# A change to a kernel

A Trainium2 kernel in Tile for eight cores. Each change is traced through the code before it is run; then its result is given, and at the end why.

## The inputs

From the reference program:

~~~python
kernel_name = 'mk_conv_preact_d2_conv_nchw64_r2_4a0ae2'
~~~

The reference program's inputs, by name, type and shape, before any split over the cores:

~~~text
x: bfloat16 [16, 32, 112, 112]
L1_conv_gn1_w: bfloat16 [32]
L1_conv_gn1_b: bfloat16 [32]
L1_conv_conv1_w: bfloat16 [32, 33, 3, 3]
L1_conv_conv1_b: bfloat16 [32]
L1_conv_gn2_w: bfloat16 [32]
L1_conv_gn2_b: bfloat16 [32]
L1_conv_conv2_w: bfloat16 [32, 33, 3, 3]
L1_conv_conv2_b: bfloat16 [32]
L1_conv_gn3_w: bfloat16 [32]
L1_conv_gn3_b: bfloat16 [32]
~~~

## The kernel

This version passes the check below.

~~~python
import numpy as np
import ml_dtypes
from concourse import mybir
import concourse.bass as bass
from concourse.replica_groups import get_dma_mask_from_physical
from concourse.libnrt import logical_to_physical_core_id, PhysicalAddress
F32 = mybir.dt.float32
BF = mybir.dt.bfloat16
ALU = mybir.AluOpType
AF = mybir.ActivationFunctionType
EPS = 1e-5
STEPS = 6
DT = 1.0 / STEPS
ACT_BANKS = (0, 1, 2)
DVE_BANKS = (3, 4, 5, 6)
NPIX = 112 * 112
EB = 8
def input_shard_spec():
    return {"x": (("core_a", "core_b", "hbm"), None, None, None)}
def _consts():
    n = 112
    k = np.arange(n)[:, None].astype(np.float64)
    m = np.arange(n)[None, :].astype(np.float64)
    d = np.cos(np.pi * (2.0 * m + 1.0) * k / (2.0 * n))
    s = np.full((n, 1), np.sqrt(2.0 / n))
    s[0, 0] = np.sqrt(1.0 / n)
    dct_t = (s * d).T
    ch = np.arange(128) % 32
    same = (ch[:, None] == ch[None, :]).astype(np.float32)
    g = np.concatenate([0.25 * same, same / (n * n), 0.25 * same * len(DVE_BANKS) / 7], axis=1).astype(np.float32)
    rep = (np.arange(32)[:, None] == ch[None, :]).astype(np.float32)
    sel = np.zeros((9, 3, 128), np.float32)
    for v in range(3):
        for t in (0, 1, 2):
            sel[3 * t, v, 0] = 1.0
            sel[3 * t + 2, v, 1] = 1.0
        if v == 1:
            sel[0:3, v, 2] = 1.0
            sel[0, v, 3] = -1.0
            sel[2, v, 4] = -1.0
        if v == 2:
            sel[6:9, v, 5] = 1.0
            sel[6, v, 6] = -1.0
            sel[8, v, 7] = -1.0
    ind = np.zeros((8, 6, 120), np.float32)
    for st in range(6):
        t = -st / STEPS
        ind[0, st, 0:8:2] = t
        ind[1, st, 1:8:2] = t
        e = ind[:, st, 8:]
        e[2, :] = t
        e[5, :] = t
        for r in (0, 3, 6):
            e[r, 0] = t
        for r in (1, 4, 7):
            e[r, 111] = t
    bf = ml_dtypes.bfloat16
    return dct_t.astype(bf), g, same.astype(bf), rep.astype(bf), sel.reshape(9, 384).astype(bf), ind.reshape(8, 720).astype(bf)
def kernel(tc, ins, outs):
    nc = tc.nc
    x, out = ins["x"], outs[0]
    PE, V, S, G = nc.tensor, nc.vector, nc.scalar, nc.gpsimd
    c_dct, c_g, c_same, c_rep, c_sel, c_ind = _consts()
    land = nc.dram_tensor("land", [16, 32, 112, 112], BF)
    with tc.sbuf_pool(name="sb", bufs=1) as sb, \
            tc.sbuf_pool(name="sm", bufs=4) as sm, \
            tc.psum_pool(name="psa", bufs=3) as psa, \
            tc.psum_pool(name="psb", bufs=3) as psb, \
            tc.psum_pool(name="pqa", bufs=1) as pqa, \
            tc.psum_pool(name="pqb", bufs=1) as pqb:
        ps, pq = (psa, psb), (pqa, pqb)
        d_dct = nc.inline_tensor(c_dct, name="c_dct")
        d_g = nc.inline_tensor(c_g, name="c_g")
        d_same = nc.inline_tensor(c_same, name="c_same")
        d_rep = nc.inline_tensor(c_rep, name="c_rep")
        d_sel = nc.inline_tensor(c_sel, name="c_sel")
        d_ind = nc.inline_tensor(c_ind, name="c_ind")
        dct = sb.tile([112, 112], BF, name="dct")
        gm = sb.tile([128, 384], F32, name="gm")
        same = sb.tile([128, 128], BF, name="same")
        rep = sb.tile([32, 128], BF, name="rep")
        sel = sb.tile([9, 3, 128], BF, name="sel")
        ind = sb.tile([128, 6, 120], BF, name="ind")
        wraw = [sb.tile([32, 33, 9], BF, name="wraw%d" % i) for i in range(2)]
        par = sb.tile([32, 6], BF, name="par")
        xh = [sb.tile([112, 32, 112], BF, name="xh%d" % i) for i in range(2)]
        xc = [sb.tile([128, 28, 112], BF, name="xc%d" % i) for i in range(2)]
        epst = sb.tile([128, 1], F32, name="epst")
        V.memset(epst[:], EPS)
        zero = sb.tile([128, 1], F32, name="zero")
        V.memset(zero[:], 0.0)
        warm = sb.tile([128, 1], F32, name="warm")
        S.activation(warm[:], epst[:], AF.Sqrt, bias=zero[:])
        G.memset(ind[:], 0.0)
        def load_x(i):
            nc.sync.dma_start(out=xh[i][:], in_=x[i].rearrange("c h w -> h c w"))
            for p in range(4):
                nc.sync.dma_start(out=xc[i][32 * p:32 * p + 32],
                                  in_=x[i].rearrange("c (i p) w -> p c i w", p=4)[p])
        nc.sync.dma_start(out=dct[:], in_=d_dct[:, :])
        load_x(0)
        nc.sync.dma_start(out=gm[:], in_=d_g[:, :])
        nc.sync.dma_start(out=same[:], in_=d_same[:, :])
        nc.sync.dma_start(out=rep[:], in_=d_rep[:, :])
        for j in range(2):
            nc.sync.dma_start(out=wraw[j][:].rearrange("o i t -> o (i t)"),
                              in_=ins["L1_conv_conv%d_w" % (j + 1)][:, :, :, :].rearrange("o i a b -> o (i a b)"))
        for j in range(3):
            nc.gpsimd.dma_start(out=par[:, 2 * j:2 * j + 1],
                                in_=ins["L1_conv_gn%d_w" % (j + 1)][:].rearrange("(c o) -> c o", o=1))
            nc.gpsimd.dma_start(out=par[:, 2 * j + 1:2 * j + 2],
                                in_=ins["L1_conv_gn%d_b" % (j + 1)][:].rearrange("(c o) -> c o", o=1))
        load_x(1)
        nc.sync.dma_start(out=sel[:].rearrange("a b c -> a (b c)"), in_=d_sel[:, :])
        nc.sync.dma_start(out=ind[0:8].rearrange("a b c -> a (b c)"), in_=d_ind[:, :])
        wb, wcor = [], []
        pp = sb.tile([128, 6], F32, name="pp")
        aw = sb.tile([128, 2], F32, name="aw")
        nbw = sb.tile([128, 2], F32, name="nbw")
        sg = sb.tile([128, 2], F32, name="sg")
        up = sb.tile([128, 4], F32, name="up")
        bk = sb.tile([128, 6, 2], F32, name="bk")
        def prep_weights():
            pv = pq[0].tile([128, 512], F32, name="pq")
            PE.matmul(pv[:, 0:6], lhsT=rep[:], rhs=par[:], start=True, stop=True)
            V.tensor_copy(pp[:], pv[:, 0:6])
            V.tensor_scalar(sg[:], pp[:, 0:4:2], 0.0, 2.0, op0=ALU.is_ge, op1=ALU.mult)
            V.tensor_scalar(sg[:], sg[:], -1.0, None, op0=ALU.add)
            V.tensor_tensor(aw[:], pp[:, 0:4:2], sg[:], op=ALU.mult)
            V.tensor_scalar(aw[:], aw[:], 1e-18, None, op0=ALU.max)
            V.reciprocal(nbw[:], aw[:])
            V.scalar_tensor_tensor(nbw[:], in0=nbw[:], scalar=-1.0, in1=pp[:, 1:4:2], op0=ALU.mult, op1=ALU.mult)
            V.tensor_scalar(up[:, 0:2], pp[:, 4:6], DT, None, op0=ALU.mult)
            V.tensor_scalar(up[:, 2:4], up[:, 0:2], sg[:, 0:1], None, op0=ALU.mult)
            V.memset(bk[:, 0], 0.0)
            for k in range(1, 6):
                V.tensor_scalar(bk[:, k, 0:1], up[:, 3:4], float(k), None, op0=ALU.mult)
                V.tensor_scalar(bk[:, k, 1:2], up[:, 3:4], 2.0 * k, None, op0=ALU.mult)
            idn = sb.tile([32, 32], BF, name="idn")
            V.tensor_scalar(idn[:], rep[:, 0:32], sg[0:32, 1:2], None, op0=ALU.mult)
            for j in range(2):
                ident = idn[:] if j == 0 else rep[:, 0:32]
                wp = sb.tile([32, 3, 5, 32], BF, name="wp%d" % j)
                G.memset(wp[:], 0.0)
                for dx in range(3):
                    G.tensor_copy(wp[:, dx, 1:4], wraw[j][:, 1:33, dx:9:3].rearrange("o i k -> o k i"))
                pw = pq[0].tile([128, 512], F32, name="pq")
                for dx in range(3):
                    for jj in range(2):
                        PE.matmul(pw[:, (dx * 2 + jj) * 32:(dx * 2 + jj) * 32 + 32],
                                  lhsT=wp[:, dx, 1 - jj:5 - jj, :], rhs=ident, start=True, stop=True)
                w = sb.tile([128, 3 + j, 3, 64], BF, name="wb%d" % j)
                wv = w[:].rearrange("p v a b -> p v (a b)")
                V.tensor_copy(wv[:, 0], pw[:, 0:192])
                V.tensor_copy(wv[0:64, 1], pw[64:128, 0:192])
                V.tensor_copy(wv[64:128, 1], pw[0:64, 0:192])
                if j == 0:
                    V.tensor_copy(wv[:, 2], wv[:, 1])
                    V.memset(w[0:32, 2, :, 0:32], 0.0)
                    V.memset(w[96:128, 2, :, 32:64], 0.0)
                else:
                    V.tensor_copy(wv[:, 2], wv[:, 0])
                    V.memset(w[0:32, 2, :, 0:32], 0.0)
                    V.tensor_copy(wv[:, 3], wv[:, 1])
                    V.memset(w[32:64, 3, :, 32:64], 0.0)
                wb.append(w)
                pt0 = pq[0].tile([128, 512], F32, name="pq")
                PE.matmul(pt0[0:9, 0:32], lhsT=wraw[j][:, 0, :], rhs=ident, start=True, stop=True)
                w0t = sb.tile([9, 32], BF, name="w0t%d" % j)
                V.tensor_copy(w0t[:], pt0[0:9, 0:32])
                pc = pq[0].tile([128, 512], F32, name="pq")
                for v in range(3):
                    PE.matmul(pc[:, 32 * v:32 * v + 32], lhsT=sel[:, v, :], rhs=w0t[:], start=True, stop=True)
                cs = []
                combos = ((0, 0), (2, 1)) if j == 0 else ((0, 0), (1, 0), (0, 2))
                for ci, (a, b) in enumerate(combos):
                    cw = sb.tile([128, 64], BF, name="cw%d%d" % (j, ci))
                    V.tensor_copy(cw[:, 0:32], pc[:, 32 * a:32 * a + 32])
                    V.tensor_copy(cw[:, 32:64], pc[:, 32 * b:32 * b + 32])
                    cs.append(cw)
                wcor.append(cs)
        def flat(ap):
            return ap.rearrange("p a b -> p (a b)")
        def stat_tail(im, tag, st, sa=None, px=None):
            tag += "ab"[im]
            pt = pq[im].tile([128, 512], F32, name="pq") if px is None else px
            pm = pt[:, 448:450]
            opened = px is not None
            def acc(col, n, lhs, rhs, stop):
                nonlocal opened
                for h in (0, 64):
                    PE.matmul(pm[h:h + 64, col:col + n], lhsT=lhs[:, h:h + 64], rhs=rhs, start=not opened, stop=stop,
                              skip_group_check=True)
                opened = True
            if sa is not None:
                n = len(ACT_BANKS)
                acc(0, 2, gm[:, 128:256], sa[:, n - 1:n + 1], False)
                for k in range(n - 1):
                    acc(0, 1, gm[:, 128:256], sa[:, k:k + 1], False)
            with tc.high_priority():
                mv = sm.tile([128, 2], F32, name="mv" + tag)
                V.bn_aggr(mv[:], st[:].rearrange("p a b -> p (a b)"))
                V.scalar_tensor_tensor(mv[:, 1:2], in0=mv[:, 0:1], scalar=mv[:, 0:1], in1=mv[:, 1:2],
                                       op0=ALU.mult, op1=ALU.add)
                acc(0, 2, gm[:, 0:128] if sa is None else gm[:, 256:384], mv[:], True)
                var = sm.tile([128, 4], F32, name="va" + tag)
                V.tensor_copy(var[:, 3:4], pm[:, 0:1])
                m = var[:, 3:4]
                V.scalar_tensor_tensor(var[:, 0:1], in0=m, scalar=m, in1=pm[:, 1:2],
                                       op0=ALU.mult, op1=ALU.subtract, reverse1=True)
                S.activation(var[:, 1:2], var[:, 0:1], AF.Sqrt, bias=epst[:, 0:1])
                V.reciprocal(var[:, 2:3], var[:, 1:2])
            return m, var
        def threshold(im, tag, sd, k, m):
            tau = sm.tile([128, 2], F32, name="tau" + tag + "ab"[im])
            V.scalar_tensor_tensor(tau[:, 0:1], in0=sd, scalar=nbw[:, k:k + 1], in1=m, op0=ALU.mult, op1=ALU.add)
            return tau
        def scale_weights(im, j, r):
            V.tensor_scalar(ws[im][j][:].rearrange("p v a b -> p (v a b)"), wb[j][:].rearrange("p v a b -> p (v a b)"),
                            r, aw[:, j:j + 1], op0=ALU.mult, op1=ALU.mult)
        yb = [sb.tile([128, 28, 112], BF, name="y%d" % i) for i in range(2)]
        x1b = [sb.tile([128, 28, 112], BF, name="x1%d" % i) for i in range(2)]
        hx = [sb.tile([128, 28, 112], BF, name="hx%d" % i) for i in range(2)]
        pb = [sb.tile([128, 28, 112], BF, name="pb%d" % i) for i in range(2)]
        tb = [sb.tile([128, 28, 112], BF, name="tb%d" % i) for i in range(2)]
        Sn = [[sb.tile([128, 28, 116], BF, name="s%d%d" % (i, k)) for k in range(2)] for i in range(2)]
        Tn = [[sb.tile([128, 28, 116], BF, name="t%d%d" % (i, k)) for k in range(2)] for i in range(2)]
        ws = [[sb.tile([128, 3 + j, 3, 64], BF, name="ws%d%d" % (i, j)) for j in range(2)] for i in range(2)]
        for i in range(2):
            for k in range(2):
                G.memset(Sn[i][k][:, :, 0:2], 0.0)
                G.memset(Sn[i][k][:, :, 114:116], 0.0)
        def norm(src, tau, dst, b0, b1, eng):
            d = dst[:, b0:b1, 2:114]
            if eng == "act":
                S.activation(d, src[:, b0:b1], AF.Relu, bias=tau[:, 1:2])
                return
            V.tensor_scalar(d, src[:, b0:b1], tau[:, 0:1], tau[:, 0:1], op0=ALU.max, op1=ALU.subtract)
        def dma(o, i):
            nc.sync.dma_start(out=o, in_=i)
        def early_y(im):
            s, t = Sn[im][0], Tn[im][0]
            G.tensor_copy(t[64:128, 0:1], s[64:128, 27:28])
            for b0, b1 in ((0, 4), (4, EB)):
                G.tensor_copy(t[0:64, b0:b1], s[0:64, b0:b1])
                a = max(b0, 1)
                G.tensor_copy(t[64:128, a:b1], s[64:128, a - 1:b1 - 1])
        def early_h(im):
            s, t = Sn[im][1], Tn[im][1]
            for b0, b1 in ((0, 4), (4, EB)):
                G.tensor_copy(t[64:128, b0:b1], s[64:128, b0:b1])
                G.tensor_copy(t[0:64, b0:b1], s[0:64, b0 + 1:b1 + 1])
        def late_y(im, b0, b1):
            s, t = Sn[im][0], Tn[im][0]
            dma(t[0:64, b0:b1], s[0:64, b0:b1])
            dma(t[64:128, b0:b1], s[64:128, b0 - 1:b1 - 1])
        def late_h(im, b0, b1):
            s, t = Sn[im][1], Tn[im][1]
            dma(t[64:128, b0:b1], s[64:128, b0:b1])
            e = min(b1, 27)
            dma(t[0:64, b0:e], s[0:64, b0 + 1:e + 1])
            if b1 == 28:
                dma(t[0:64, 27:28], s[0:64, 0:1])
        def conv(im, ci, step, st, sa, px=None):
            s, t = Sn[im][ci], Tn[im][ci]
            w = ws[im][ci]
            src = ((t, 1), (s, 0)) if ci == 0 else ((s, 0), (t, 1))
            corr = step > 0
            iN = ind[:, step, 0:8].rearrange("p (a b) -> p a b", b=2)
            iE = ind[:, step, 8:120]
            h = hx[im]
            for b in range(7):
                pt = ps[im].tile([128, 4, 112], F32, name="pt")
                ops = [[], []]
                for hf in range(2):
                    o = pt[64 * hf:64 * hf + 64]
                    seam = None
                    if hf == 0 and b == 0:
                        seam, wv, cv = 0, 2, wcor[ci][1]
                    elif ci == 1 and hf == 1 and b == 6:
                        seam, wv, cv = 3, 3, wcor[ci][2]
                    tl, wn = src[hf]
                    if seam is None:
                        r0, r1 = 0, 4
                    else:
                        r0, r1 = (1, 4) if seam == 0 else (0, 3)
                        for dx in range(3):
                            ops[hf].append((o[:, seam], w[:, wv, dx], tl[:, 4 * b + seam, dx + 1:dx + 113]))
                        if corr:
                            ops[hf].append((o[:, seam], cv[:], iE))
                    for dx in range(3):
                        ops[hf].append((o[:, r0:r1], w[:, wn, dx], tl[:, 4 * b + r0:4 * b + r1, dx + 1:dx + 113]))
                    if corr:
                        ops[hf].append((o[:, r0:r1, 0:112:111], wcor[ci][0][:], iN[:, r0:r1]))
                for q in range(max(len(ops[0]), len(ops[1]))):
                    for hf in range(2):
                        if q < len(ops[hf]):
                            oo, l, r = ops[hf][q]
                            PE.matmul(oo, lhsT=l, rhs=r, start=q == 0, stop=q == len(ops[hf]) - 1,
                                      skip_group_check=True)
                hb = h[:, 4 * b:4 * b + 4]
                if b in ACT_BANKS:
                    k = ACT_BANKS.index(b)
                    S.activation(hb, pt[:], AF.Copy, accum_out=sa[:, k:k + 1])
                    if b == ACT_BANKS[-1]:
                        S.activation(tb[im][:, 0:4 * b + 4], h[:, 0:4 * b + 4], AF.Square,
                                     accum_out=sa[:, k + 1:k + 2])
                else:
                    S.activation(hb, pt[:], AF.Copy)
                    V.bn_stats(st[:, b - DVE_BANKS[0]], flat(hb))
                if px is not None:
                    pr = pb[im][:, 4 * b:4 * b + 4]
                    G.tensor_tensor(pr, yb[im][:, 4 * b:4 * b + 4], hb, op=ALU.mult)
                    for h0 in (0, 64):
                        PE.matmul(px[h0:h0 + 64, 0:448], lhsT=same[:, h0:h0 + 64], rhs=flat(pr), start=b == 0, stop=b == 6,
                                  skip_group_check=True)
        def image(im):
            X = "ab"[im]
            st = sm.tile([128, 7, 6], F32, name="st" + X)
            for b in range(7):
                V.bn_stats(st[:, b], flat(xc[im][:, 4 * b:4 * b + 4]))
            o1 = sb.tile([112, 112, 32], BF, name="o1" + X)
            for g in range(8):
                pt = ps[im].tile([128, 4, 112], F32, name="pt")
                for c in range(4):
                    PE.matmul(pt[0:112, c], lhsT=xh[im][:, 4 * g + c, :], rhs=dct[:],
                              start=True, stop=True, skip_group_check=True)
                S.activation(o1[:, :, 4 * g:4 * g + 4].rearrange("p k c -> p c k"), pt[0:112], AF.Copy)
            m, vs = stat_tail(im, "x", st)
            yield "dct1"
            x1 = x1b[im]
            st = sm.tile([128, 7, 6], F32, name="st" + X)
            for b in range(7):
                pt = ps[im].tile([128, 4, 112], F32, name="pt")
                for k in range(4):
                    i = 4 * b + k
                    PE.matmul(pt[:, k], lhsT=o1[:, 4 * i:4 * i + 4, :], rhs=dct[:],
                              start=True, stop=True, skip_group_check=True)
                if b == 0:
                    V.memset(pt[0:32, 0, 0:1], 0.0)
                xb = flat(x1[:, 4 * b:4 * b + 4])
                V.scalar_tensor_tensor(xb, in0=flat(pt[:]), scalar=vs[:, 2:3],
                                       in1=flat(xc[im][:, 4 * b:4 * b + 4]), op0=ALU.mult, op1=ALU.add)
                V.bn_stats(st[:, b], xb)
            yield "dct2"
            m, vs = stat_tail(im, "y", st)
            v0 = sm.tile([128, 4], F32, name="v0" + X)
            V.tensor_tensor(v0[:, 0:1], vs[:, 2:3], sg[:, 0:1], op=ALU.mult)
            V.scalar_tensor_tensor(v0[:, 1:2], in0=m, scalar=-1.0, in1=v0[:, 0:1], op0=ALU.mult, op1=ALU.mult)
            y = yb[im]
            for b0, b1 in ((14, 28), (0, 14)):
                V.tensor_scalar(y[:, b0:b1], x1[:, b0:b1], v0[:, 0:1], v0[:, 1:2], op0=ALU.mult, op1=ALU.add)
            V.scalar_tensor_tensor(v0[:, 2:3], in0=vs[:, 0:1], scalar=vs[:, 2:3], in1=vs[:, 2:3],
                                   op0=ALU.mult, op1=ALU.mult)
            sd = sm.tile([128, 2], F32, name="sd" + X)
            S.activation(sd[:, 0:1], v0[:, 2:3], AF.Sqrt, bias=epst[:, 0:1])
            m = zero[:]
            vy = v0[:, 2:3]
            yield "y0"
            for step in range(STEPS):
                last = step == STEPS - 1
                with tc.high_priority():
                    V.reciprocal(sd[:, 1:2], sd[:, 0:1])
                    tau = threshold(im, "u", sd[:, 0:1], 0, m)
                    scale_weights(im, 0, sd[:, 1:2])
                    norm(y, tau, Sn[im][0], 27, 28, "dve")
                    norm(y, tau, Sn[im][0], 0, EB, "dve")
                    early_y(im)
                    for b0, b1 in ((EB, 16), (16, 27)):
                        norm(y, tau, Sn[im][0], b0, b1, "dve")
                        late_y(im, b0, b1 if b1 < 27 else 28)
                if last:
                    V.tensor_scalar(tb[im][:], y[:], sg[:, 0:1], None, op0=ALU.mult)
                    G.tensor_tensor(y[:], tb[im][:], x1[:], op=ALU.add)
                yield "norm1"
                st = sm.tile([128, len(DVE_BANKS), 6], F32, name="sv" + X)
                sa = sm.tile([128, 8], F32, name="sa" + X)
                conv(im, 0, step, st, sa)
                yield "conv1"
                m, vs = stat_tail(im, "c", st, sa)
                with tc.high_priority():
                    tau = threshold(im, "c", vs[:, 1:2], 1, m)
                    norm(hx[im], tau, Sn[im][1], 0, EB + 1, "dve")
                    scale_weights(im, 1, vs[:, 2:3])
                    early_h(im)
                    norm(hx[im], tau, Sn[im][1], EB + 1, 17, "dve")
                    late_h(im, EB, 16)
                    norm(hx[im], tau, Sn[im][1], 17, 28, "dve")
                    late_h(im, 16, 28)
                yield "norm2"
                st = sm.tile([128, len(DVE_BANKS), 6], F32, name="sv" + X)
                sa = sm.tile([128, 8], F32, name="sa" + X)
                px = None if last else pq[im].tile([128, 512], F32, name="pq")
                conv(im, 1, step, st, sa, px)
                yield "conv2"
                m, vs = stat_tail(im, "d", st, sa, px)
                u = 0 if last else 2
                sc = sm.tile([128, 2], F32, name="sc" + X)
                V.tensor_tensor(sc[:, 0:1], vs[:, 2:3], up[:, u:u + 1], op=ALU.mult)
                V.scalar_tensor_tensor(sc[:, 1:2], in0=m, scalar=sc[:, 0:1], in1=up[:, u + 1:u + 2],
                                       op0=ALU.mult, op1=ALU.subtract, reverse1=True)
                if not last:
                    sx = sm.tile([128, 4], F32, name="sx" + X)
                    S.activation(flat(pb[im][:, 0:4]), px[:, 0:448], AF.Copy, scale=2.0 / NPIX, accum_out=sx[:, 0:1])
                    V.scalar_tensor_tensor(sx[:, 1:2], in0=m, scalar=bk[:, step, 1:2], in1=sx[:, 0:1],
                                           op0=ALU.mult, op1=ALU.subtract, reverse1=True)
                    V.scalar_tensor_tensor(sx[:, 2:3], in0=vs[:, 0:1], scalar=sc[:, 0:1], in1=sx[:, 1:2],
                                           op0=ALU.mult, op1=ALU.add)
                    V.scalar_tensor_tensor(sx[:, 3:4], in0=sx[:, 2:3], scalar=sc[:, 0:1], in1=vy,
                                           op0=ALU.mult, op1=ALU.add)
                    vy = sx[:, 3:4]
                    sd = sm.tile([128, 2], F32, name="sd" + X)
                    S.activation(sd[:, 0:1], vy, AF.Sqrt, bias=epst[:, 0:1])
                t = tb[im]
                for ck, (b0, b1) in enumerate(((14, 28), (0, 14))):
                    V.tensor_scalar(t[:, b0:b1], hx[im][:, b0:b1], sc[:, 0:1], sc[:, 1:2], op0=ALU.mult, op1=ALU.add)
                    V.tensor_tensor(y[:, b0:b1], y[:, b0:b1], t[:, b0:b1], op=ALU.add)
                m = bk[:, step + 1, 0:1] if not last else None
                yield "end"
        prep_weights()
        a, b = image(0), image(1)
        for _ in range(7):
            next(a)
        pend = [b, a]
        while pend:
            for g in list(pend):
                if next(g, None) is None:
                    pend.remove(g)
        with tc.collective(replica_groups=[list(range(8))], shared_outs=[land[:]], sems=8) as cc:
            for arm in tc.SwitchCoreId([mybir.EngineType.Pool, mybir.EngineType.SP]):
                rank = arm.logical % 8
                tgt = logical_to_physical_core_id(arm.logical - rank, arm.node_id_4)
                pa = PhysicalAddress.from_phys(tgt, node_id=arm.node_id_4)
                if rank == 0:
                    cc.wait_entry_barrier(synchronizes=[land[:]])
                    for s in range(2):
                        for p in range(4):
                            nc.sync.dma_start(out=out[s].rearrange("c (i p) w -> p c i w", p=4)[p],
                                              in_=yb[s][32 * p:32 * p + 32])
                    for r in range(1, 8):
                        src = logical_to_physical_core_id(arm.logical + r, arm.node_id_4)
                        n = bin(get_dma_mask_from_physical(src, tgt)).count("1")
                        cc.wait_inc(cc.sems[r], 2 * n, acquire=[land[2 * r:2 * r + 2]])
                        nc.sync.dma_start(out=out[2 * r:2 * r + 2].rearrange("b c h w -> (b c) (h w)"),
                                          in_=land[2 * r:2 * r + 2].rearrange("b c h w -> (b c) (h w)"))
                else:
                    m = get_dma_mask_from_physical(int(arm) % 128, tgt)
                    bits = [i for i in range(16) if m >> i & 1]
                    n = len(bits) // 4
                    for s in range(2):
                        cc.remote_dma_fused([bass.RemoteDMATransfer(
                            dma_engine_mask=sum(1 << q for q in bits[n * p:n * p + n]),
                            srcs=[yb[s][32 * p:32 * p + 32].rearrange("c i w -> c (i w)")],
                            dsts=[bass.Dst(land[2 * rank + s].rearrange("c (i p) w -> p c i w", p=4)[p],
                                           rid=pa.rid, pnc=pa.pnc, write_sem=cc.sems[rank].sem)],
                            alu_op=bass.HOSTGEN_ALU_COPY) for p in range(4)])
~~~

## The check

Each version is built for the chip and then run in the instruction-level simulator with its race detector on. The run must end, and the outputs must be finite and agree with the reference within bounds. A version can fail by a data race, a semaphore race, a deadlock, NaN or inf, wrong values, a read of memory that it has not written, or a refusal by the build. The simulator fills memory that was never written with NaN and refuses most reads of bytes that still belong to an earlier tile. Tile gives a tile its slot at its first write; tiles of one tag take their slots in the order in which the code first writes them, while other ready work may be reordered; a deadlock over slots is found when the kernel is built.

## Change 1, to the kernel above

~~~diff
--- before.py
+++ after.py
@@ -11,8 +11,10 @@
 EPS = 1e-5
 STEPS = 6
 DT = 1.0 / STEPS
-ACT_BANKS = (0, 1, 2)
-DVE_BANKS = (3, 4, 5, 6)
+ORDER = ((1, 2, 3, 4, 5, 6, 0), (0, 1, 2, 3, 4, 5, 6))
+N_ACT = 3
+N_DVE = 7 - N_ACT
+DVE_PROD = (2, 4)
 NPIX = 112 * 112
 EB = 8
 def input_shard_spec():
@@ -27,7 +29,7 @@
     dct_t = (s * d).T
     ch = np.arange(128) % 32
     same = (ch[:, None] == ch[None, :]).astype(np.float32)
-    g = np.concatenate([0.25 * same, same / (n * n), 0.25 * same * len(DVE_BANKS) / 7], axis=1).astype(np.float32)
+    g = np.concatenate([0.25 * same, same / (n * n), 0.25 * same * N_DVE / 7], axis=1).astype(np.float32)
     rep = (np.arange(32)[:, None] == ch[None, :]).astype(np.float32)
     sel = np.zeros((9, 3, 128), np.float32)
     for v in range(3):
@@ -193,7 +195,7 @@
                               skip_group_check=True)
                 opened = True
             if sa is not None:
-                n = len(ACT_BANKS)
+                n = N_ACT
                 acc(0, 2, gm[:, 128:256], sa[:, n - 1:n + 1], False)
                 for k in range(n - 1):
                     acc(0, 1, gm[:, 128:256], sa[:, k:k + 1], False)
@@ -212,12 +214,14 @@
                 V.reciprocal(var[:, 2:3], var[:, 1:2])
             return m, var
         def threshold(im, tag, sd, k, m):
-            tau = sm.tile([128, 2], F32, name="tau" + tag + "ab"[im])
+            tau = sm.tile([128, 1], F32, name="tau" + tag + "ab"[im])
             V.scalar_tensor_tensor(tau[:, 0:1], in0=sd, scalar=nbw[:, k:k + 1], in1=m, op0=ALU.mult, op1=ALU.add)
             return tau
         def scale_weights(im, j, r):
-            V.tensor_scalar(ws[im][j][:].rearrange("p v a b -> p (v a b)"), wb[j][:].rearrange("p v a b -> p (v a b)"),
-                            r, aw[:, j:j + 1], op0=ALU.mult, op1=ALU.mult)
+            q = sm.tile([128, 1], F32, name="q%d" % j + "ab"[im])
+            V.tensor_tensor(q[:], r, aw[:, j:j + 1], op=ALU.mult)
+            S.activation(ws[im][j][:].rearrange("p v a b -> p (v a b)"), wb[j][:].rearrange("p v a b -> p (v a b)"),
+                         AF.Copy, scale=q[:, 0:1])
         yb = [sb.tile([128, 28, 112], BF, name="y%d" % i) for i in range(2)]
         x1b = [sb.tile([128, 28, 112], BF, name="x1%d" % i) for i in range(2)]
         hx = [sb.tile([128, 28, 112], BF, name="hx%d" % i) for i in range(2)]
@@ -230,37 +234,27 @@
             for k in range(2):
                 G.memset(Sn[i][k][:, :, 0:2], 0.0)
                 G.memset(Sn[i][k][:, :, 114:116], 0.0)
-        def norm(src, tau, dst, b0, b1, eng):
-            d = dst[:, b0:b1, 2:114]
-            if eng == "act":
-                S.activation(d, src[:, b0:b1], AF.Relu, bias=tau[:, 1:2])
-                return
-            V.tensor_scalar(d, src[:, b0:b1], tau[:, 0:1], tau[:, 0:1], op0=ALU.max, op1=ALU.subtract)
+        def norm(src, tau, dst, s0, d0, n, lo=0, hi=128):
+            V.tensor_scalar(dst[lo:hi, d0:d0 + n, 2:114], src[lo:hi, s0:s0 + n], tau[lo:hi, 0:1], tau[lo:hi, 0:1],
+                            op0=ALU.max, op1=ALU.subtract)
         def dma(o, i):
             nc.sync.dma_start(out=o, in_=i)
-        def early_y(im):
-            s, t = Sn[im][0], Tn[im][0]
-            G.tensor_copy(t[64:128, 0:1], s[64:128, 27:28])
-            for b0, b1 in ((0, 4), (4, EB)):
-                G.tensor_copy(t[0:64, b0:b1], s[0:64, b0:b1])
+        def pool(o, i):
+            G.tensor_copy(o, i)
+        def shift(im, ci, b0, b1, cp):
+            s, t = Sn[im][ci], Tn[im][ci]
+            if ci == 0:
+                cp(t[0:64, b0:b1], s[0:64, b0:b1])
                 a = max(b0, 1)
-                G.tensor_copy(t[64:128, a:b1], s[64:128, a - 1:b1 - 1])
-        def early_h(im):
-            s, t = Sn[im][1], Tn[im][1]
-            for b0, b1 in ((0, 4), (4, EB)):
-                G.tensor_copy(t[64:128, b0:b1], s[64:128, b0:b1])
-                G.tensor_copy(t[0:64, b0:b1], s[0:64, b0 + 1:b1 + 1])
-        def late_y(im, b0, b1):
-            s, t = Sn[im][0], Tn[im][0]
-            dma(t[0:64, b0:b1], s[0:64, b0:b1])
-            dma(t[64:128, b0:b1], s[64:128, b0 - 1:b1 - 1])
-        def late_h(im, b0, b1):
-            s, t = Sn[im][1], Tn[im][1]
-            dma(t[64:128, b0:b1], s[64:128, b0:b1])
-            e = min(b1, 27)
-            dma(t[0:64, b0:e], s[0:64, b0 + 1:e + 1])
-            if b1 == 28:
-                dma(t[0:64, 27:28], s[0:64, 0:1])
+                cp(t[64:128, a:b1], s[64:128, a - 1:b1 - 1])
+                if b0 == 0:
+                    cp(t[64:128, 0:1], s[64:128, 27:28])
+            else:
+                cp(t[64:128, b0:b1], s[64:128, b0:b1])
+                e = min(b1, 27)
+                cp(t[0:64, b0:e], s[0:64, b0 + 1:e + 1])
+                if b1 == 28:
+                    cp(t[0:64, 27:28], s[0:64, 0:1])
         def conv(im, ci, step, st, sa, px=None):
             s, t = Sn[im][ci], Tn[im][ci]
             w = ws[im][ci]
@@ -269,7 +263,7 @@
             iN = ind[:, step, 0:8].rearrange("p (a b) -> p a b", b=2)
             iE = ind[:, step, 8:120]
             h = hx[im]
-            for b in range(7):
+            for n, b in enumerate(ORDER[ci]):
                 pt = ps[im].tile([128, 4, 112], F32, name="pt")
                 ops = [[], []]
                 for hf in range(2):
@@ -299,21 +293,26 @@
                             PE.matmul(oo, lhsT=l, rhs=r, start=q == 0, stop=q == len(ops[hf]) - 1,
                                       skip_group_check=True)
                 hb = h[:, 4 * b:4 * b + 4]
-                if b in ACT_BANKS:
-                    k = ACT_BANKS.index(b)
-                    S.activation(hb, pt[:], AF.Copy, accum_out=sa[:, k:k + 1])
-                    if b == ACT_BANKS[-1]:
-                        S.activation(tb[im][:, 0:4 * b + 4], h[:, 0:4 * b + 4], AF.Square,
-                                     accum_out=sa[:, k + 1:k + 2])
+                if n < N_ACT:
+                    S.activation(hb, pt[:], AF.Copy, accum_out=sa[:, n:n + 1])
+                    if n == N_ACT - 1:
+                        b0 = 4 * ORDER[ci][0]
+                        S.activation(pb[im][:, b0:b0 + 4 * N_ACT], h[:, b0:b0 + 4 * N_ACT], AF.Square,
+                                     accum_out=sa[:, n + 1:n + 2])
+                elif n == 6:
+                    V.bn_stats(st[:, n - N_ACT], flat(pt[:]))
+                    S.activation(hb, pt[:], AF.Copy)
                 else:
                     S.activation(hb, pt[:], AF.Copy)
-                    V.bn_stats(st[:, b - DVE_BANKS[0]], flat(hb))
+                    V.bn_stats(st[:, n - N_ACT], flat(hb))
                 if px is not None:
-                    pr = pb[im][:, 4 * b:4 * b + 4]
-                    G.tensor_tensor(pr, yb[im][:, 4 * b:4 * b + 4], hb, op=ALU.mult)
+                    e = V if b in DVE_PROD else G
+                    e.tensor_tensor(tb[im][:, 4 * b:4 * b + 4], yb[im][:, 4 * b:4 * b + 4], hb, op=ALU.mult)
+            if px is not None:
+                for b in range(7):
                     for h0 in (0, 64):
-                        PE.matmul(px[h0:h0 + 64, 0:448], lhsT=same[:, h0:h0 + 64], rhs=flat(pr), start=b == 0, stop=b == 6,
-                                  skip_group_check=True)
+                        PE.matmul(px[h0:h0 + 64, 0:448], lhsT=same[:, h0:h0 + 64], rhs=flat(tb[im][:, 4 * b:4 * b + 4]),
+                                  start=b == 0, stop=b == 6, skip_group_check=True)
         def image(im):
             X = "ab"[im]
             st = sm.tile([128, 7, 6], F32, name="st" + X)
@@ -359,36 +358,48 @@
             yield "y0"
             for step in range(STEPS):
                 last = step == STEPS - 1
+                SN, TN = Sn[im][0], Tn[im][0]
                 with tc.high_priority():
+                    tau = threshold(im, "u", sd[:, 0:1], 0, m)
                     V.reciprocal(sd[:, 1:2], sd[:, 0:1])
-                    tau = threshold(im, "u", sd[:, 0:1], 0, m)
                     scale_weights(im, 0, sd[:, 1:2])
-                    norm(y, tau, Sn[im][0], 27, 28, "dve")
-                    norm(y, tau, Sn[im][0], 0, EB, "dve")
-                    early_y(im)
-                    for b0, b1 in ((EB, 16), (16, 27)):
-                        norm(y, tau, Sn[im][0], b0, b1, "dve")
-                        late_y(im, b0, b1 if b1 < 27 else 28)
+                    norm(y, tau, SN, 3, 3, 5)
+                    norm(y, tau, TN, 4, 4, 4, 0, 64)
+                    norm(y, tau, TN, 3, 4, 4, 64, 128)
+                    if step == 0:
+                        upd = lambda b0, b1: None
+                    upd(10, 19)
+                    norm(y, tau, SN, 8, 8, 11)
+                    shift(im, 0, 8, 12, pool)
+                    shift(im, 0, 12, 20, dma)
+                    upd(19, 28)
+                    norm(y, tau, SN, 19, 19, 9)
+                    shift(im, 0, 20, 28, dma)
+                    norm(y, tau, SN, 0, 0, 3)
+                    shift(im, 0, 0, 4, dma)
                 if last:
                     V.tensor_scalar(tb[im][:], y[:], sg[:, 0:1], None, op0=ALU.mult)
                     G.tensor_tensor(y[:], tb[im][:], x1[:], op=ALU.add)
                 yield "norm1"
-                st = sm.tile([128, len(DVE_BANKS), 6], F32, name="sv" + X)
+                st = sm.tile([128, N_DVE, 6], F32, name="sv" + X)
                 sa = sm.tile([128, 8], F32, name="sa" + X)
                 conv(im, 0, step, st, sa)
                 yield "conv1"
                 m, vs = stat_tail(im, "c", st, sa)
+                SN, TN, h = Sn[im][1], Tn[im][1], hx[im]
                 with tc.high_priority():
+                    scale_weights(im, 1, vs[:, 2:3])
                     tau = threshold(im, "c", vs[:, 1:2], 1, m)
-                    norm(hx[im], tau, Sn[im][1], 0, EB + 1, "dve")
-                    scale_weights(im, 1, vs[:, 2:3])
-                    early_h(im)
-                    norm(hx[im], tau, Sn[im][1], EB + 1, 17, "dve")
-                    late_h(im, EB, 16)
-                    norm(hx[im], tau, Sn[im][1], 17, 28, "dve")
-                    late_h(im, 16, 28)
+                    norm(h, tau, SN, 0, 0, 5)
+                    norm(h, tau, TN, 1, 0, 4, 0, 64)
+                    norm(h, tau, TN, 0, 0, 4, 64, 128)
+                    norm(h, tau, SN, 5, 5, 8)
+                    shift(im, 1, 4, 8, pool)
+                    norm(h, tau, SN, 13, 13, 15)
+                    shift(im, 1, 8, 16, dma)
+                    shift(im, 1, 16, 28, dma)
                 yield "norm2"
-                st = sm.tile([128, len(DVE_BANKS), 6], F32, name="sv" + X)
+                st = sm.tile([128, N_DVE, 6], F32, name="sv" + X)
                 sa = sm.tile([128, 8], F32, name="sa" + X)
                 px = None if last else pq[im].tile([128, 512], F32, name="pq")
                 conv(im, 1, step, st, sa, px)
@@ -411,10 +422,15 @@
                     vy = sx[:, 3:4]
                     sd = sm.tile([128, 2], F32, name="sd" + X)
                     S.activation(sd[:, 0:1], vy, AF.Sqrt, bias=epst[:, 0:1])
-                t = tb[im]
-                for ck, (b0, b1) in enumerate(((14, 28), (0, 14))):
-                    V.tensor_scalar(t[:, b0:b1], hx[im][:, b0:b1], sc[:, 0:1], sc[:, 1:2], op0=ALU.mult, op1=ALU.add)
-                    V.tensor_tensor(y[:, b0:b1], y[:, b0:b1], t[:, b0:b1], op=ALU.add)
+                def upd(b0, b1, sc=sc):
+                    t = tb[im][:, b0:b1]
+                    V.tensor_scalar(t, hx[im][:, b0:b1], sc[:, 0:1], sc[:, 1:2], op0=ALU.mult, op1=ALU.add)
+                    V.tensor_tensor(y[:, b0:b1], y[:, b0:b1], t, op=ALU.add)
+                with tc.high_priority():
+                    upd(0, 10)
+                    if last:
+                        upd(10, 19)
+                        upd(19, 28)
                 m = bk[:, step + 1, 0:1] if not last else None
                 yield "end"
         prep_weights()
~~~

### Trace

**Step 1. Hunks in order.**
- Constants: `ORDER`, `N_ACT = 3`, `N_DVE = 4`, `DVE_PROD` replace the bank tuples. `gm`'s third block still has the factor 4/7.
- `stat_tail`: `n = N_ACT`.
- `threshold`: `tau` shrinks to [128, 1].
- `scale_weights`: new `q` tiles in `sm`; the scaling moves to ScalarE with a per-partition scale.
- `norm`: separate source row, destination row, count and partition range.
- `shift` replaces the early and late helpers on `Sn`/`Tn`.
- `conv`: banks follow `ORDER[ci]`, squares go to `pb`, products to `tb`, the last bank's `bn_stats` reads PSUM, and the `px` matmuls come after the loop.
- Step loop: part of the update of `y` is deferred through the closure `upd`; the row ranges of `norm` and `shift` are new.
- Step end: `upd(0, 10)`, and all rows when `last`.

**Step 2. Statistics indices.** For ci = 0 the trips are n=0 with b=1, n=3 with b=4, and n=6 with b=0. ScalarE takes b = 1, 2, 3 and writes `sa` columns 0, 1, 2. At n=2, `b0 = 4` and the square covers rows 4 to 15 with its sum in column 3. Those are exactly the three banks just evacuated. For ci = 1 it is rows 0 to 11. `st[:, n - N_ACT]` runs 0 to 3, which fits [128, 4, 6]. In `stat_tail`, `sa[:, 2:4]` supplies a sum and the square sum, then columns 0 and 1 add to the sum. The counts agree.

**Step 3. PSUM reads at n=6.** `V.bn_stats(st[:, n - N_ACT], flat(pt[:]))` and `S.activation(hb, pt[:], AF.Copy)` read one bank from two engines. The Trainium skill's PSUM page says that even read against read collides. Both accesses belong to one tile and Tile serializes same-bank pairs of two engines, so this closes. VectorE takes one PSUM input, 448 fp32 per partition, inside the 2 KiB bank.

**Step 4. `scale_weights`.** `q` is written by `V.tensor_tensor(q[:], r, aw[:, j:j + 1], op=ALU.mult)` before ScalarE reads it. `r` is `sd[:, 1:2]`, and the reciprocal stands before the call. For j=1 it is `vs[:, 2:3]`, written in `stat_tail`. The scale is a [128, 1] pointer, a form the ScalarE page describes. No unwritten operand here.

**Step 5. Products and `px`.** Are the product buffers read after being overwritten? `tb` rows 4b to 4b+3 are written per bank, and the seven pairs of matmuls read them after the loop. `upd` rewrites `tb` later, and Tile tracks that write after read. `start=b == 0` is first in the bank for each half; `stat_tail` then runs with `opened` true, so columns 448:450 have clear bits and overwrite first. The two `h0` halves lie in different quadrants. Consistent.

**Step 6. Deferred update.** At the end of step k, `upd(0, 10)` runs. Step k+1 then calls `upd(10, 19)` and `upd(19, 28)` with the old `sc` bound by default. `hx` is overwritten only by `conv` after `"norm1"`. Row needs: the first three norms read `y` rows 3 to 7, the next reads 8 to 18, then 19 to 27, then 0 to 2. Every row of `y` is updated before its read. In the last step all three parts run at the end, so `yb` is complete before the store.

**Step 7. `Sn`/`Tn` rows for ci = 0, by hand.**
- `norm(y, tau, SN, 3, 3, 5)`: `SN` rows 3 to 7.
- `norm(y, tau, TN, 4, 4, 4, 0, 64)`: `TN` low, rows 4 to 7.
- `norm(y, tau, TN, 3, 4, 4, 64, 128)`: `TN` high, rows 4 to 7 from 3 to 6, the one-row shift that `shift` uses.
- `norm(y, tau, SN, 8, 8, 11)`: `d0:d0 + n` is 8:19, so `SN` rows 8 to 18.
- `shift(im, 0, 8, 12, pool)`: low reads rows 8 to 11, high reads 7 to 10. All written.
- `shift(im, 0, 12, 20, dma)`: high reads `s[64:128, 11:19]`, rows 11 to 18, written. Low executes `cp(t[0:64, b0:b1], s[0:64, b0:b1])`, which reads `s[0:64, 12:20]`, rows 12 to 19.

Is row 19 written by then? Its only writer in a step is `norm(y, tau, SN, 19, 19, 9)`, which the code places after this DMA. At step 0 nothing has written columns 2:114 of row 19 of `Sn[im][0]`: the setup memsets cover only `[:, :, 0:2]` and `[:, :, 114:116]`. Tile keeps program order for dependent accesses, so the later norm waits for the DMA's read instead of feeding it.

**Step 8. Is the row repaired before use?** `shift(im, 0, 20, 28, dma)` writes `TN` low rows 20 to 27; `shift(im, 0, 0, 4, dma)` writes rows 0 to 3. No later write reaches `TN` low row 19. In `conv` ci = 0, `src = ((t, 1), (s, 0))`, and bank b=4 on the low half reads `tl[:, 16:20, ...]` over all 128 partitions, row 19 included. So step 0 feeds never-written bytes to the matmul. From step 1 on, the row would hold the previous step's value.

**Step 9. ci = 1 rows, briefly.** `SN` gets 0 to 4, `TN` low 0 to 3 from `h` 1 to 4, and `TN` high 0 to 3. `SN` 5 to 12 precedes `shift(im, 1, 4, 8, pool)`, which reads at most row 8. `SN` 13 to 27 precedes both DMAs, and row 27 low comes from `s[0:64, 0:1]`. This side is covered.

**Step 10. Weighing.** Only step 7 leaves a fault, and it is certain on every schedule: image 0, step 0, a DMA reads row 19 of `Sn[0][0]`, whose interior has no writer yet. The simulator holds NaN there. The read of unwritten memory comes first, and stale values in later steps rank behind it. The forecast is a failure by a read of never-written memory.

Verdict before the run: it reads memory that it has not written, or goes out of bounds (chance of passing: 3 in 100).

### Result

The version read memory that it had not written, or went out of bounds.

~~~text
concourse.bass_interp.WorkerFailure: Worker process crashed during simulation: 1 (exit code 1), 2 (exit code 1), 3 (exit code 1), 4 (exit code 1), 5 (exit code 1), 6 (exit code 1), 7 (exit code 1), 8 (exit code 1)
Worker 1 raised RuntimeError: Attempt to read data for sbuf tensor t00_176 (id: 42) accessed memory that's partially uninitialized
(The other workers' errors are in this exception's `raised`, and on stderr.)
~~~

## Trying a fix

The message names `t00`, which is `Tn[0][0]`, not the `s00` that step 7 reads. The setup zeroes columns 0:2 and 114:116 of `Sn` alone. Before the change, full-width copies brought them into `Tn`. Now `norm(y, tau, TN, 4, 4, 4, 0, 64)` and its high twin write only 2:114, and no shift covers rows 4 to 7. Bank 1, first in `ORDER[0]`, reads columns `dx + 1:dx + 113`: column 1 at dx=0, column 114 at dx=2, both unwritten. For ci = 1, rows 0 to 3 of `Tn` have the same gap. A repair can zero the edges of all four `Tn` tiles; one setup covers every step. Step 7's row 19 is a second fault: it must be updated and normalised before `shift(im, 0, 12, 20, dma)`, so the split moves to 20.

~~~diff
--- before.py
+++ after.py
@@ -235,4 +235,6 @@
                 G.memset(Sn[i][k][:, :, 0:2], 0.0)
                 G.memset(Sn[i][k][:, :, 114:116], 0.0)
+                V.memset(Tn[i][k][:, :, 0:2], 0.0)
+                V.memset(Tn[i][k][:, :, 114:116], 0.0)
         def norm(src, tau, dst, s0, d0, n, lo=0, hi=128):
             V.tensor_scalar(dst[lo:hi, d0:d0 + n, 2:114], src[lo:hi, s0:s0 + n], tau[lo:hi, 0:1], tau[lo:hi, 0:1],
@@ -369,10 +371,10 @@
                     if step == 0:
                         upd = lambda b0, b1: None
-                    upd(10, 19)
-                    norm(y, tau, SN, 8, 8, 11)
+                    upd(10, 20)
+                    norm(y, tau, SN, 8, 8, 12)
                     shift(im, 0, 8, 12, pool)
                     shift(im, 0, 12, 20, dma)
-                    upd(19, 28)
-                    norm(y, tau, SN, 19, 19, 9)
+                    upd(20, 28)
+                    norm(y, tau, SN, 20, 20, 8)
                     shift(im, 0, 20, 28, dma)
                     norm(y, tau, SN, 0, 0, 3)
~~~

The direct norms now fill columns 2:114 of `Tn` beside zeroed edges, and full-width shifts rewrite those edges with zeros. Rows 8 to 19 of `Sn` exist before the DMA reads row 19, and rows 20 to 27 follow, so every row of `y` is still updated once and before its norm. No tile is added. The remaining risk is a fault in the reordered banks, the deferred update or the late `px` matmuls, which the crash stopped from running. Chance of passing: 88 in 100.

The patched version passed the check.

The pass confirms that the two hunk groups together suffice in the simulator; no chip ran the patched version. Neither group was tested alone, so the need for the row 19 hunks rests on the code. Both cure their fault and keep the change's direct norms. The DMA of rows 12 to 19 now waits for one more updated row; placing it after the norm that began at row 19 would also serve.

## Why change 1 failed

Two rules decide the case. The check asks that a byte be written before a convolution matmul or a copy reads it. Tile keeps dependent accesses in code order, so an access that needs a value must stand after its writer in the code. Whole-row copies from `Sn`, whose margins the setup had zeroed, met the first rule before the change. `late_y` met the second: each call came after the norm of the rows that it read.

On a chip both faults would harm the result. The convolution's padding would be undefined where zeros are needed, and in both images the low half of the first convolution would miss row 19's current values.

The trace in hindsight. The outcome was reached by a cause other than the one reported. Steps 7 and 8 decided it, on row 19 of `Sn[0][0]`. That fault is real by the code, and the patched version removes it by moving the split to 20, but the message names a `Tn` tile.

Step 9 is false in "This side is covered": rows 0 to 3 of `Tn[0][1]` also lack columns 0, 1, 114 and 115, and `conv` reads 1 and 114.

Step 10 is false in "Only step 7 leaves a fault": the margins of `Tn` are another one.

Step 7 listed rows of `TN` and left the columns outside 2:114 unchecked. Worker 1 stopped on `t00`, so the row 19 read was not reached on its core.

To carry over. When direct writes to a sub-range of columns replace whole-row copies into a padded buffer, check that something else still writes the padding which the reader's shifted window touches; check rows and columns separately, and go on looking after the first fault is found.
